# A change to a kernel

A Trainium2 kernel in Tile for eight cores. Each change is traced through the code before it is run; then its result is given, and at the end why.

## The inputs

From the reference program:

~~~python
kernel_name = 'mk_hybrid_d1_jaxref_r8_a8eea0'
~~~

The reference program's inputs, by name, type and shape, before any split over the cores:

~~~text
L0_attn_a_x: bfloat16 [1, 2048, 128]
L0_attn_a_Wq: bfloat16 [128, 128]
L0_attn_a_bq: bfloat16 [128]
L0_attn_a_Wk: bfloat16 [128, 8]
L0_attn_a_bk: bfloat16 [8]
L0_attn_a_Wv: bfloat16 [128, 8]
L0_attn_a_bv: bfloat16 [8]
L0_attn_a_Wo: bfloat16 [128, 128]
L0_attn_a_bo: bfloat16 [128]
L0_attn_b_W_toP: bfloat16 [128, 64]
L0_attn_b_W_U: bfloat16 [128, 64, 4]
L0_attn_b_W_F: bfloat16 [128, 64]
L0_attn_b_W_V: bfloat16 [64, 4]
L0_attn_b_W_lam: bfloat16 [64, 64]
L0_attn_b_B_mat: bfloat16 [64, 64]
L0_attn_b_C_mat: bfloat16 [64, 64]
L0_attn_b_W_fromP: bfloat16 [64, 128]
L0_ffn_sim_matrix: bfloat16 [128, 16]
L0_ffn_gates: bfloat16 [16]
L0_ffn_q_proj: bfloat16 [16, 128, 128]
L0_ffn_k_proj: bfloat16 [16, 128, 128]
L0_ffn_v_proj: bfloat16 [16, 128, 128]
L0_ffn_o_proj: bfloat16 [16, 128, 128]
~~~

## The kernel

This version passes the check below. Parts that the changes do not touch are left out, as marked.

~~~python
import numpy as np
import ml_dtypes
import concourse.bass as bass
import concourse.tile as tile
from concourse import mybir
from concourse.kernels.custom_comms.mesh import tile_mesh_allgather_device
F32 = mybir.dt.float32
F32R = mybir.dt.float32r
F16 = mybir.dt.float16
BF = mybir.dt.bfloat16
ALU = mybir.AluOpType
ACTF = mybir.ActivationFunctionType
AX = mybir.AxisListType
GROUPS = [list(range(8))]
T, D, NB = 2048, 128, 16
E = 16
def input_shard_spec():
    return {}
def _tables():
    bf = ml_dtypes.bfloat16
    half = 4
    theta = (10000.0 ** (-np.arange(half, dtype=np.float32) / half)).astype(np.float32)
# ... lines 23 to 44 left out
    return c(idf), c(csz), c(cb), c(mk.astype(bf))
def rev(ap):
    dims = [list(d) for d in ap.ap]
    st, n = dims[-1]
    dims[-1] = [-st, n]
    return bass.AP(ap.tensor, ap.offset + st * (n - 1), dims)
def bc(ap, shape):
    return ap.to_broadcast(list(shape))
def exact(tc, I, out, tabs):
    nc = tc.nc
    V, S, PE, SP = nc.vector, nc.scalar, nc.tensor, nc.sync
    cf_d, csz_d, mk_d = tabs
    from contextlib import ExitStack
    with ExitStack() as es:
        cp = es.enter_context(tc.sbuf_pool(name="x_const", bufs=1))
        wk = es.enter_context(tc.sbuf_pool(name="x_work", bufs=1))
        pp = es.enter_context(tc.psum_pool(name="x_ps", bufs=1))
        def load(src, shape, name, stage=True):
            t = cp.tile(list(shape), F32, name="x_" + name)
            if not stage:
                SP.dma_start(out=t[:], in_=src)
                return t
            b = wk.tile(list(shape), BF, name="xb_" + name, tag="xb", bufs=2)
            SP.dma_start(out=b[:], in_=src)
            V.tensor_copy(out=t[:], in_=b[:])
            return t
        X = load(I["attn_a_x"][0, :, :].rearrange("(b p) c -> p b c", p=128), (128, NB, 128), "x")
        idf = load(cf_d[:, :], (128, 128), "idf", False)
        cs = load(csz_d[:, 8:24, :], (128, NB, 8), "cs", False)
        ops = pp.tile([128, 2048], F32, name="x_big", tag="S")
        band = cp.tile([128, 31, 128], BF, name="x_band")
        tri = wk.tile([128, 128], BF, name="x_tri")
        trf = wk.tile([128, 128], F32, name="x_trf")
        SP.dma_start(out=tri[:], in_=mk_d[:, 0, 7, :])
        V.tensor_copy(out=trf[:], in_=tri[:])
# ... lines 80 to 82 left out
        V.tensor_scalar(out=band[:, 15, :], in0=ops[:, 0:128], scalar1=0.5, scalar2=-3.0e38, op0=ALU.is_lt, op1=ALU.mult)
        c = cp.tile([128, 4], F32, name="x_eps")
        V.memset(c[:, 0:1], 1e-5)
        V.memset(c[:, 1:2], 1e-12)
        ind = cp.tile([128, 16], F32, name="x_ind")
        V.tensor_reduce(out=ind[:], in_=idf[:].rearrange("p (h d) -> p h d", d=8), axis=AX.X, op=ALU.add)
        def sqrt_inv(o, v, bias, scale=1.0):
            S.activation(out=o, in_=v, func=ACTF.Ln, scale=scale, bias=bias)
            S.activation(out=o, in_=o, func=ACTF.Exp, scale=-0.5)
        def norm(b):
            xb = wk.tile([128, 128], F32, name="x_xb")
            V.tensor_copy(out=xb[:].unsqueeze(1), in_=X[:, bass.ds(b, 1), :])
            s6 = wk.tile([128, 6], F32, name="x_s6")
            mv = wk.tile([128, 2], F32, name="x_mv")
            V.bn_stats(out=s6[:], in_=xb[:])
            V.bn_aggr(out=mv[:], in_=s6[:])
            sqrt_inv(mv[:, 1:2], mv[:, 1:2], c[:, 0:1])
            xn = wk.tile([128, 128], F32, name="x_xn")
            V.tensor_scalar(out=xn[:], in0=xb[:], scalar1=mv[:, 0:1], scalar2=mv[:, 1:2], op0=ALU.subtract, op1=ALU.mult)
            return xb, xn, tr(xn[:], "x_xnT")
        def tr(src, name):
            t_ps = pp.tile([128, 512], F32, name="x_t", tag="T", bufs=2)
            PE.transpose(t_ps[:, 0:128], src, idf[:])
            t = wk.tile([128, 128], F32, name=name)
            V.tensor_copy(out=t[:], in_=t_ps[:, 0:128])
            return t
        def softmax_av(qT, KT, Vv, width, scale, b):
            for j in range(4):
                PE.matmul(ops[:, j * 512:(j + 1) * 512], lhsT=qT, rhs=KT[:, j * 512:(j + 1) * 512], start=True, stop=True)
            P = wk.tile([128, NB, 128], F32, name="x_P")
# ... lines 113 to 116 left out
            m = wk.tile([128, 2], F32, name="x_m")
            V.tensor_reduce(out=m[:, 0:1], in_=P2, axis=AX.X, op=ALU.max)
            V.tensor_scalar(out=m[:, 1:2], in0=m[:, 0:1], scalar1=-1.0, scalar2=None, op0=ALU.mult)
            l = wk.tile([128, 1], F32, name="x_l")
            S.activation(out=P2, in_=P2, func=ACTF.Exp, bias=m[:, 1:2], accum_out=l[:])
            V.reciprocal(out=l[:], in_=l[:])
            PT = wk.tile([128, NB, 128], F32, name="x_PT")
            for j in range(4):
                t_ps = pp.tile([128, 512], F32, name="x_t4", tag="T", bufs=2)
# ... lines 126 to 128 left out
            o_ps = pp.tile([128, 512], F32, name="x_o", tag="O")
            for j in range(NB):
                PE.matmul(o_ps[:, 0:width], lhsT=PT[:, j, :], rhs=Vv[:, j, :], start=(j == 0), stop=(j == NB - 1))
            o = wk.tile([128, 128], F32, name="x_ob")
            V.tensor_scalar(out=o[:, 0:width], in0=o_ps[:, 0:width], scalar1=l[:], scalar2=None, op0=ALU.mult)
            return o
        def mm(lhsT, rhs, n, rows=128):
            p = pp.tile([128, 512], F32, name="x_w", tag="W")
            PE.matmul(p[0:rows, 0:n], lhsT=lhsT, rhs=rhs, start=True, stop=True)
            return p[0:rows, 0:n]
        with ExitStack() as st:
            ap_ = st.enter_context(tc.sbuf_pool(name="x_att", bufs=1))
            Wb = ap_.tile([128, 272], BF, name="x_Wb")
            W = ap_.tile([128, 272], F32, name="x_W")
            bb = ap_.tile([128, 272], BF, name="x_bb")
            bi = ap_.tile([128, 272], F32, name="x_bi")
# ... lines 145 to 149 left out
            Qa = ap_.tile([128, NB, 128], F32, name="x_Qa")
            KTa = ap_.tile([128, 2048], F32, name="x_KTa")
            Va = ap_.tile([128, NB, 8], F32, name="x_Va")
            with tc.For_i(0, NB, 1) as b:
                _, _, xnT = norm(b)
                r = wk.tile([128, 18, 8], F32, name="x_r")
                V.tensor_tensor(out=r[:].rearrange("p a b -> p (a b)"), in0=mm(xnT[:], W[:, 0:144], 144), in1=bi[:, 0:144], op=ALU.add)
                rr = wk.tile([128, 2, 17, 4], F32, name="x_rr")
                cb_ = wk.tile([128, 1, 8], F32, name="x_cb")
# ... lines 159 to 165 left out
                k16 = wk.tile([128, 16, 8], F32, name="x_k16")
# ... lines 167 to 169 left out
            with tc.For_i(0, NB, 1) as b:
                qb = wk.tile([128, 128], F32, name="x_qb")
                V.tensor_copy(out=qb[:].unsqueeze(1), in_=Qa[:, bass.ds(b, 1), :])
                qT = tr(qb[:], "x_qT")
                ob = wk.tile([128, 128], F32, name="x_oa")
                with tc.For_i(0, 16, 1) as h:
                    qh = wk.tile([128, 128], F32, name="x_qh")
# ... lines 177 to 180 left out
                y = wk.tile([128, 128], F32, name="x_y")
                V.tensor_tensor(out=y[:], in0=mm(oT[:], W[:, 144:272], 128), in1=bi[:, 144:272], op=ALU.add)
                V.tensor_tensor(out=X[:, bass.ds(b, 1), :], in0=X[:, bass.ds(b, 1), :], in1=y[:].unsqueeze(1), op=ALU.add)
        def ffn():
            with ExitStack() as st:
                fp = st.enter_context(tc.sbuf_pool(name="x_ffn", bufs=1))
                Wf = {}
                for nm in "qkvo":
                    Wf[nm] = fp.tile([128, E, 128], F32, name="x_W" + nm)
                    b_ = wk.tile([128, E, 128], BF, name="xb_p", tag="xb", bufs=2)
                    SP.dma_start(out=b_[:], in_=I["ffn_%s_proj" % nm][:, :, :].rearrange("e c h -> c e h"))
                    V.tensor_copy(out=Wf[nm][:], in_=b_[:])
                simb = fp.tile([128, E], BF, name="x_simb")
                gb = fp.tile([128, E], BF, name="x_gb")
                SP.dma_start(out=simb[:], in_=I["ffn_sim_matrix"][:, :])
                SP.dma_start(out=gb[:], in_=bc(I["ffn_gates"][:].unsqueeze(0), (128, E)))
                simf = fp.tile([128, E], F32, name="x_simf")
                sq = fp.tile([128, E], F32, name="x_sq")
                sg = fp.tile([128, E], F32, name="x_sg")
                ones = fp.tile([128, 128], F32, name="x_ones")
# ... lines 201 to 208 left out
                QTf = fp.tile([128, 2048], F32, name="x_QTf")
                KTf = fp.tile([128, 2048], F32, name="x_KTf")
                Vf = fp.tile([128, NB, 128], F32, name="x_Vf")
                RWf = fp.tile([128, NB, E], F32, name="x_RWf")
                with tc.For_i(0, NB, 1) as b:
                    _, xn, xnT = norm(b)
                    xq = wk.tile([128, 128], F32, name="x_sqr")
                    ri = wk.tile([128, 4], F32, name="x_ri")
# ... lines 217 to 219 left out
                    lg = wk.tile([128, E], F32, name="x_lg")
                    V.scalar_tensor_tensor(out=lg[:], in0=mm(xnT[:], simf[:], E), scalar=ri[:, 0:1], in1=sg[:], op0=ALU.mult, op1=ALU.subtract)
                    m8 = wk.tile([128, 8], F32, name="x_m8")
# ... lines 223 to 226 left out
                    ex = wk.tile([128, E], F32, name="x_ex")
                    S.activation(out=ex[:], in_=lg[:], func=ACTF.Exp, bias=ri[:, 1:2])
                    tm = wk.tile([128, E], F32, name="x_tm")
# ... lines 230 to 232 left out
                    rw = wk.tile([128, E], F32, name="x_rw")
# ... lines 234 to 237 left out
                    acc = wk.tile([128, 3, 128], F32, name="x_acc")
                    V.memset(acc[:], 0.0)
                    for e in range(E):
                        p = pp.tile([128, 512], F32, name="x_p3", tag="W")
# ... lines 242 to 249 left out
                with tc.For_i(0, NB, 1) as b:
                    qT = wk.tile([128, 128], F32, name="x_qT2")
# ... lines 252 to 254 left out
                    rw = wk.tile([128, 1, E], F32, name="x_rw2")
                    V.tensor_copy(out=rw[:], in_=RWf[:, bass.ds(b, 1), :])
                    y = wk.tile([128, 128], F32, name="x_y2")
# ... lines 258 to 263 left out
        with ExitStack() as st:
            sp_ = st.enter_context(tc.sbuf_pool(name="x_ssm", bufs=1))
            def ld(src, shape, name):
                t = sp_.tile(list(shape), F32, name="x_" + name)
                b_ = wk.tile(list(shape), BF, name="xb_" + name, tag="xb", bufs=2)
                SP.dma_start(out=b_[:], in_=src)
                V.tensor_copy(out=t[:], in_=b_[:])
                return t
            Wt = ld(I["attn_b_W_toP"][:, :], (128, 64), "toP")
            WF = ld(I["attn_b_W_F"][:, :], (128, 64), "WF")
            U = ld(I["attn_b_W_U"][:, :, :].rearrange("d p a -> d (p a)"), (128, 256), "U")
# ... lines 275 to 280 left out
            us = sp_.tile([128, 64], F32, name="x_us")
            V.tensor_reduce(out=us[:], in_=U[:].rearrange("d (p a) -> d p a", a=4), axis=AX.X, op=ALU.add)
            V.tensor_tensor(out=Wt[:], in0=Wt[:], in1=us[:], op=ALU.add)
            car = sp_.tile([64, 1], F32, name="x_car")
            V.memset(car[:], 0.0)
            def sigm(src, name):
                g = wk.tile([64, 128], F32, name=name)
                V.tensor_scalar(out=g[:], in0=src, scalar1=-80.0, scalar2=None, op0=ALU.max)
                S.activation(out=g[:], in_=g[:], func=ACTF.Exp, scale=-1.0)
                V.tensor_scalar(out=g[:], in0=g[:], scalar1=1.0, scalar2=None, op0=ALU.add)
                V.reciprocal(out=g[:], in_=g[:])
                return g
            with tc.For_i(0, NB, 1) as b:
                xb, _, xnT = norm(b)
                t = wk.tile([64, 128], F32, name="x_tt")
# ... lines 296 to 298 left out
                s = wk.tile([64, 128], F32, name="x_s")
# ... lines 300 to 302 left out
                y = wk.tile([128, 128], F32, name="x_y3")
# ... lines 304 to 306 left out
        Xb = cp.tile([128, NB, 128], BF, name="x_Xb")
        V.tensor_copy(out=Xb[:], in_=X[:])
        SP.dma_start(out=out[0, :, :].rearrange("(b p) c -> p b c", p=128), in_=Xb[:])
def kernel(tc, ins, outs):
    nc = tc.nc
    V, S, G, PE, SP = nc.vector, nc.scalar, nc.gpsimd, nc.tensor, nc.sync
    out = outs[0]
    I = {k.replace("L0_", ""): v for k, v in ins.items()}
# ... lines 315 to 322 left out
    total = gpool.tile([1, 1], mybir.dt.int32, name="total")
    es = ExitStack()
    with es:
        cp = es.enter_context(tc.sbuf_pool(name="const", bufs=1))
        wk = es.enter_context(tc.sbuf_pool(name="work", bufs=2))
        one = es.enter_context(tc.sbuf_pool(name="one", bufs=1))
# ... lines 329 to 331 left out
        xo = cp.tile([128, 2, 128], BF, name="xo")
        x_sb = cp.tile([128, NB, 128], BF, name="x_sb")
        cb = cp.tile([128, 384], BF, name="cb")
        Wraw = cp.tile([128, 212], BF, name="Wraw")
        bia = cp.tile([128, 356], BF, name="bia")
        csz = cp.tile([128, 24, 8], F32, name="csz")
        identf_t = cp.tile([128, 128], F32, name="identf")
        S.preload_act_table_set("natural_log_exp_and_others")
        S.dma_start(out=cb[:], in_=cb_d[:, :])
        S.dma_start(out=Wraw[:, 20:148], in_=I["attn_a_Wq"][:, :])
        S.dma_start(out=Wraw[:, 0:8], in_=I["attn_a_Wk"][:, :])
# ... lines 343 to 349 left out
        sim = cp.tile([128, E], BF, name="sim")
        SP.dma_start(out=sim[:], in_=I["ffn_sim_matrix"][:, :])
        ET = mybir.EngineType
# ... lines 353 to 356 left out
        identf = identf_t[:]
        cenf = cp.tile([128, 128], F32, name="cenf")
# ... lines 359 to 361 left out
        Wo = cp.tile([128, 128], BF, name="Wo")
        WU = cp.tile([128, 64, 4], BF, name="WU")
        WV = cp.tile([128, 256], BF, name="WV")
        WtF = cp.tile([128, 128], BF, name="WtF")
        W64 = cp.tile([64, 64 + 64 + 64 + 128], BF, name="W64")
        hot = cp.tile([128, 16], F32, name="hot")
        lamB = cp.tile([128, 128], BF, name="lamB")
        G.memset(lamB[:], 0.0)
        mask = cp.tile([128, 2, 8, 128], BF, name="mask")
        Wp = {}
        for nm in ("q", "k", "v", "o"):
            Wp[nm] = cp.tile([128, E, 128], BF, name="Wp_" + nm)
        def warmer(pool, tag="warm"):
            w = pool.tile([128, 512], F32, name="warm", tag=tag)
            def run(n):
                for _ in range(n):
                    PE.matmul(w[:], lhsT=ident, rhs=x_sb[:, 0:4, :].rearrange("p a b -> p (a b)"), start=True, stop=True)
            return run
        eps = cp.tile([128, 4], F32, name="eps")
        ones_b = cp.tile([128, 128], BF, name="ones_b")
        ones_f = cp.tile([128, 128], F32, name="ones_f")
        QTOK = cp.tile([128, 16, 64], BF, name="QTOK")
        KZ = cp.tile([128, 25, 64], BF, name="KZ")
        VZ = cp.tile([128, 24, 34], F32R, name="VZ")
        KT = cp.tile([128, 9, 128], BF, name="KT")
        KT2 = cp.tile([128, 9, 128], BF, name="KT2")
        QT = cp.tile([128, 1024], BF, name="QT")
# ... lines 389 to 401 left out
        pS = psA.enter_context(tc.psum_pool(name="pS", bufs=2))
        pO = psA.enter_context(tc.psum_pool(name="pO", bufs=1))
        xT = cp.tile([128, NB, 128], BF, name="xT")
        st = cp.tile([128, NB, 6], F32, name="st")
        Wc_ps = pS.tile([128, 1024], F32, name="Wc_ps", tag="S")
        Wc = cp.tile([128, 212], BF, name="Wc")
        Wl = cp.tile([128, 212], BF, name="Wl")
        Wcf = cp.tile([128, 212], F32, name="Wcf")
        for i in range(4):
            xT_ps = pO.tile([128, 1024], BF, name="xT_ps%d" % i, tag="o%d" % i)
# ... lines 412 to 426 left out
        d1 = cp.tile([128, NB], F32, name="d1")
        d2 = cp.tile([128, NB], F32, name="d2")
        rz = cp.tile([128, 24], F32, name="rz")
        V.tensor_tensor(out=d1[:], in0=st[:, :, 1], in1=st[:, :, 4], op=ALU.subtract)
        V.tensor_tensor(out=d2[:], in0=st[:, :, 2], in1=st[:, :, 5], op=ALU.add)
        V.scalar_tensor_tensor(out=d1[:], in0=d1[:], scalar=32.0, in1=d1[:], op0=ALU.mult, op1=ALU.mult)
        V.tensor_tensor(out=d2[:], in0=d2[:], in1=d1[:], op=ALU.add)
        S.activation(out=d1[:], in_=d2[:], func=ACTF.Ln, scale=1.0 / 128.0, bias=eps[:, 0:1])
        S.activation(out=rz[:, 8:24], in_=d1[:], func=ACTF.Exp, scale=-0.5)
        S.activation(out=rz[:, 0:8], in_=rev(d1[:, 0:8]), func=ACTF.Exp, scale=-0.5)
        kv_ps = pS.tile([128, 1024], F32, name="kv_ps", tag="S")
        kv3 = kv_ps[:, 0:480].rearrange("p (b c) -> p b c", c=20)
        first = list(range(8, 20)) + list(range(8))
# ... lines 440 to 443 left out
        xTo = cp.tile([128, 2, 128], BF, name="xTo")
        for k in range(2):
            V.tensor_copy(out=xTo[:, k:k + 1, :], in_=xT[:, bass.ds(offs[k], 1), :])
        rso = cp.tile([128, 2], F32, name="rso")
        cso = cp.tile([128, 2, 8], F32, name="cso")
# ... lines 449 to 453 left out
        q_ps = pO.tile([128, 512], F32, name="q_ps", tag="o1")
# ... lines 455 to 459 left out
        simf = cp.tile([128, E], F32, name="simf")
        sim2 = cp.tile([128, E], F32, name="sim2")
        simn = cp.tile([128, E], F32, name="simn")
        simc = cp.tile([128, E], F32, name="simc")
# ... lines 464 to 468 left out
        ss_ps = pO.tile([128, 512], F32, name="ss_ps", tag="o3")
        PE.matmul(ss_ps[:, 0:E], lhsT=ones_f[:], rhs=sim2[:], start=True, stop=True)
        warm_up(7)
        kv = cp.tile([128, 24, 12], F32, name="kv")
        vz = cp.tile([128, 24, 8], F32, name="vz")
        qn = cp.tile([128, 2, 192], F32, name="qn")
        qt = cp.tile([128, 2, 2, 16, 4], F32, name="qt")
        kr = cp.tile([128, 24, 2, 4], F32, name="kr")
        Vw = cp.tile([128, 17, 34], F32R, name="Vw")
        Vd = cp.tile([128, 2, 34], F32R, name="Vd")
        q0 = qn[:, :, 0:128].rearrange("p k (h d) -> p k h d", d=8)
        qr0 = qn[:, :, 128:192].rearrange("p k (h d) -> p k h d", d=4)
        def qsb(k):
            V.scalar_tensor_tensor(out=qn[:, k, :], in0=q_ps[:, k * 192:(k + 1) * 192], scalar=rso[:, k:k + 1], in1=bia[:, 20:212], op0=ALU.mult, op1=ALU.add)
        V.tensor_tensor(out=kv[:], in0=kv3[:, :, 0:12], in1=bc(rz[:].unsqueeze(2), (128, 24, 12)), op=ALU.mult)
        S.copy(out=vz[:], in_=kv3[:, :, 12:20])
        S.activation(out=sim2[:], in_=ss_ps[:, 0:E], func=ACTF.Ln, bias=eps[:, 1:2])
        S.activation(out=sim2[:], in_=sim2[:], func=ACTF.Exp, scale=-0.5)
        V.tensor_tensor(out=kv[:], in0=kv[:], in1=bc(bia[:, 0:12].unsqueeze(1), (128, 24, 12)), op=ALU.add)
        qsb(0)
        V.tensor_tensor(out=kr[:, :, 0, :], in0=kv[:, :, 0:4], in1=csz[:, :, 0:4], op=ALU.mult)
        V.tensor_tensor(out=kr[:, :, 1, :], in0=kv[:, :, 8:12], in1=csz[:, :, 4:8], op=ALU.mult)
        qsb(1)
        V.tensor_tensor(out=kv[:, :, 0:4], in0=kr[:, :, 0, :], in1=kr[:, :, 1, :], op=ALU.add)
        V.tensor_tensor(out=qt[:, 0], in0=q0[:, :, :, 0:4], in1=bc(cso[:, :, 0:4].unsqueeze(2), (128, 2, 16, 4)), op=ALU.mult)
        V.tensor_tensor(out=qt[:, 1], in0=qr0, in1=bc(cso[:, :, 4:8].unsqueeze(2), (128, 2, 16, 4)), op=ALU.mult)
# ... lines 495 to 500 left out
        V.tensor_tensor(out=q0[:, :, :, 0:4], in0=qt[:, 0], in1=qt[:, 1], op=ALU.add)
# ... lines 502 to 505 left out
        kx = cp.tile([64, 64], BF, name="kx")
# ... lines 507 to 511 left out
        G.tensor_tensor(out=simn[:], in0=simf[:], in1=sim2[:], op=ALU.mult)
        G.tensor_scalar(out=cenf[:], in0=identf, scalar1=-1.0 / 128.0, scalar2=None, op0=ALU.add)
        for a, b, c in ((0, 8, 0), (8, 24, 17)):
            G.tensor_copy(out=VZ[:, a:b, c:c + 8], in_=vz[:, a:b, :])
            G.tensor_tensor(out=VZ[:, a:b, c + 8:c + 16], in0=vz[:, a:b, :], in1=VZ[:, a:b, c:c + 8].bitcast(F32), op=ALU.subtract)
        G.tensor_copy(out=Vw[:], in_=VZ[:, bass.ds(7 - pid, 17), :])
        for h in range(2):
            G.tensor_copy(out=Vd[0:64, h, :], in_=Vw[64 * h:64 * h + 64, 0, :])
            G.tensor_copy(out=Vd[64:128, h, :], in_=Vw[64 * h:64 * h + 64, 16, :])
        PE.matmul(ss_ps[:, 64:64 + E], lhsT=cenf[:], rhs=simn[:], start=True, stop=True)
        V.tensor_copy(out=simc[:], in_=ss_ps[:, 64:64 + E])
        kt_ps = [pS.tile([128, 1024], F32, name="kt_ps%d" % i, tag="S") for i in range(2)]
        kt3 = [t[:].bitcast(BF)[:, 0:640].rearrange("p (g c) -> p g c", c=128) for t in kt_ps]
        npid = pidP * (-1)
        for g in range(9):
            PE.transpose(kt3[0][:, g, :] if g < 4 else kt3[1][:, g - 4, :], KZ[:, bass.ds(npid + (7 + 2 * g), 2), :].rearrange("p a b -> p (a b)"), ident)
        S.copy(out=KT[:, 0:4, :], in_=kt3[0][:, 0:4, :])
        S.copy(out=KT[:, 4:9, :], in_=kt3[1][:, 0:5, :])
        QT3 = QT[:].rearrange("p (n c) -> p n c", c=128)
        for c in range(2):
            qt_ps = pO.tile([128, 1024], BF, name="qt_ps%d" % c, tag="o%d" % c)
# ... lines 533 to 537 left out
        kt2_ps = pO.tile([128, 1024], BF, name="kt2_ps", tag="o3")
# ... lines 539 to 541 left out
        V.tensor_copy(out=kx[:], in_=KT[0:64, 0, 64:128])
        V.tensor_copy(out=KT[0:64, 0, 64:128], in_=KT[0:64, 8, 0:64])
        V.tensor_copy(out=KT[0:64, 8, 0:64], in_=kx[:])
        V.tensor_copy(out=KT[64:128, 8, :], in_=KT[0:64, 8, :])
        V.tensor_copy(out=KT2[:, 1:9, :], in_=kt23[:])
        V.tensor_copy(out=KT2[64:128, 8, :], in_=KT[0:64, 0, :])
# ... lines 548 to 565 left out
        units = [(t, g, c) for c in range(2) for t, g in [(0, g) for g in (1, 2, 0, 3, 4, 5, 6, 7, 8)] + [(1, g) for g in (8, 1, 2, 3, 4, 5, 6, 7)]]
        pend = []
        oS = cp.tile([34, 2048], F32, name="oS")
        O_t = {}
        navs = {}
        def evac(c, cp_):
            for i in range(2):
                cp_(out=oS[:, (2 * i + c) * 512:(2 * i + c + 1) * 512], in_=O_t[c, i, 0][0:34, :])
            for i in range(2):
                o = oS[:, (2 * i + c) * 512:(2 * i + c + 1) * 512]
                V.tensor_tensor(out=o, in0=o, in1=O_t[c, i, 1][0:34, :], op=ALU.add)
        def flush(n):
            while len(pend) > n:
                P, t, g, c = pend.pop(0)
                if (c, 0, 0) not in O_t:
                    if c:
                        evac(0, V.tensor_copy)
                    for i in range(2):
                        for j in range(2):
                            O_t[c, i, j] = pO.tile([128, 512], F32, name="O%d%d%d" % (c, i, j), tag="o%d" % (2 * i + j))
                            navs[c, i, j] = 0
                half = (t, g) == (0, 8)
                for i in range(2):
                    sl_ = 2 * g + i - t
                    lhsT = Vd[:, 1, :] if half else Vw[:, sl_, :] if sl_ % 16 else Vd[:, 0, :]
                    for j in range(2):
                        rows = slice(64 * j, 64 * j + 64)
                        navs[c, i, j] += 1
                        o = O_t[c, i, j][0:34, :]
                        if half:
                            o = o.rearrange("p (a b) -> p a b", b=128)[:, :, 64:128]
                        rhs = P[rows, i, 0:256].rearrange("p (a b) -> p a b", b=64) if half else P[rows, i, :]
                        PE.matmul(o, lhsT=lhsT[rows], rhs=rhs, start=navs[c, i, j] == 1, stop=navs[c, i, j] == 17, skip_group_check=True)
        sg = cp.tile([128, E], F32, name="sg")
        Y = cp.tile([128, 64, 4], F32, name="Y")
        Weff = cp.tile([128, 64], F32, name="Weff")
        W64f = cp.tile([64, 320], F32, name="W64f")
        WuF = cp.tile([128, 128], F32, name="WuF")
        Wtf = cp.tile([128, 128], F32, name="Wtf")
        WCF = cp.tile([128, 128], F32, name="WCF")
        lamF = cp.tile([128, 128], F32, name="lamF")
        sel = cp.tile([128, 2, 64], F32, name="sel")
        WT = cp.tile([64, 192], F32, name="WT")
        Wof = cp.tile([128, 128], F32, name="Wof")
        xob = cp.tile([128, 2, 128], F32, name="xob")
        identh_t = cp.tile([128, 128], F16, name="identh")
        identh = identh_t[:]
        big = cp.tile([128, 2, 8], F32, name="big")
        G.memset(big[:], 3.0e38)
        rwT = cp.tile([128, 256], BF, name="rwT")
        G.memset(rwT[:], 0.0)
        zz = cp.tile([128, 128], F32, name="zz")
        G.memset(zz[:], 0.0)
        G.tensor_copy(out=sel[:], in_=bc(identf[:, 0:64].unsqueeze(1), (128, 2, 64)))
        for idx, (t, g, c) in enumerate(units):
            s_ps = pS.tile([128, 1024], F32, name="s_ps", tag="S")
            half = (t, g) == (0, 8)
            n = 256 if half else 512
            for i in range(2):
                rows = slice(64 * i, 64 * i + 64)
                PE.matmul(s_ps[:, 512 * i:512 * i + n], lhsT=(KT2 if t else KT)[rows, g, :],
                          rhs=QT3[rows, 4 * c:4 * c + 4, 64:128] if half else QT[rows, c * 512:(c + 1) * 512], start=True, stop=True)
            P = wk.tile([128, 2, 512], F32R, name="P", bufs=6)
            S.activation(out=P[:, :, 0:n], in_=s_ps[:].rearrange("p (a b) -> p a b", b=512)[:, :, 0:n], func=ACTF.Exp, scale=scA)
            if half or (t, g) in ((0, 0), (1, 8)):
                for i in range(2) if half else (t,):
                    w = 64 if half else 128
                    Pm = P[:, i, 0:n].rearrange("p (a b) -> p a b", b=w)
                    V.tensor_tensor(out=Pm, in0=Pm.bitcast(F32), in1=bc(tri64[:, 0:w].unsqueeze(1), (128, 4, w)), op=ALU.mult)
            pend.append((P, t, g, c))
            flush(2)
            if idx == 12:
                S.activation(out=sg[:], in_=bia[:, 340:356], func=ACTF.Exp, scale=-1.0)
                V.tensor_scalar(out=sg[:], in0=sg[:], scalar1=1.0, scalar2=None, op0=ALU.add)
# ... lines 640 to 649 left out
        flush(0)
        evac(1, S.copy)
        LA = cp.tile([128, 34], F32, name="LA")
        lA = LA[:, 0:32].rearrange("p (h k) -> p h k", k=2)
        rl = cp.tile([128, 16, 2], F32, name="rl")
        oM = cp.tile([128, 16, 2, 8], F32, name="oM")
        oN = cp.tile([128, 2, 16, 8], F32, name="oN")
        oT = cp.tile([128, 256], F32, name="oT")
        oN5 = oN[:].rearrange("p k (g i) d -> p i g k d", i=2)
        for i in range(2):
            ot_ps = pS.tile([128, 1024], F32, name="ot_ps", tag="S")
            ot3 = ot_ps[:, 0:512].rearrange("p (h c) -> p h c", c=64)
            for g in range(8):
                PE.transpose(ot3[:, g, 0:34], oS[:, (8 * i + g) * 128:(8 * i + g + 1) * 128], identf[0:34, 0:34])
            ot4 = ot3[:, :, 0:34].rearrange("p h (k c) -> p h k c", k=2)
            hs = slice(8 * i, 8 * i + 8)
            V.reciprocal(out=rl[:, hs], in_=ot4[:, :, :, 16])
            V.tensor_reduce(out=oM[:, hs], in_=ot4[:, :, :, 0:16].rearrange("p h k (c d) -> p h k d c", c=2), axis=AX.X, op=ALU.add)
            V.tensor_tensor(out=oN5[:, i], in0=oM[:, hs], in1=bc(rl[:, hs].unsqueeze(3), (128, 8, 2, 8)), op=ALU.mult)
            S.copy(out=lA[:, hs], in_=ot4[:, :, :, 16])
        warm_up = warmer(pO, "o2")
        warm_up(4)
        for k in range(2):
            oT_ps = pO.tile([128, 512], F32, name="oT_ps%d" % k, tag="o%d" % k)
            PE.transpose(oT_ps[:, 0:128], oN[:, k].rearrange("p a b -> p (a b)"), identf)
            S.copy(out=oT[:, k * 128:(k + 1) * 128], in_=oT_ps[:, 0:128])
        warm_up(1)
        x1 = cp.tile([128, 2, 128], F32, name="x1")
        for k in range(2):
            pr_ps = pO.tile([128, 512], F32, name="pr_ps%d" % k, tag="o%d" % k)
# ... lines 680 to 684 left out
        ENG = {mybir.EngineType.DVE, mybir.EngineType.PE, mybir.EngineType.Activation}
        def stats(xin, l2):
            s6 = wk.tile([128, 2, 6], F32, name="s6")
            mv = wk.tile([128, 2, 2], F32, name="mv")
# ... lines 689 to 692 left out
            lnv = wk.tile([128, 2], F32, name="lnv")
            rs = wk.tile([128, 2], F32, name="rs")
            riv = None
            if l2:
                lnw = wk.tile([128, 2], F32, name="lnw")
                riv = wk.tile([128, 2], F32, name="riv")
# ... lines 699 to 704 left out
        def ffn(xin, xout, L, M, li, after=None):
            st_ = ExitStack()
            with st_:
# ... lines 708 to 710 left out
                xrT = wk.tile([128, 256], F32, name="xrT")
                for k in range(2):
                    sl = slice(k * 128, (k + 1) * 128)
                    xr_ps = pp.tile([128, 512], F32, name="xr_ps%d" % k, tag="b%d" % k)
                    PE.transpose(xr_ps[:, 0:128], xin[:, k, :], identf)
                    S.copy(out=xrT[:, sl], in_=xr_ps[:, 0:128])
                warm_up(1)
                lg_ps = pp.tile([128, 512], F32, name="lg_ps", tag="b2")
                for k in range(2):
                    PE.matmul(lg_ps[:, k * 16:(k + 1) * 16], lhsT=xrT[:, k * 128:(k + 1) * 128], rhs=simc[:], start=True, stop=True)
                if li == 1:
                    wt_ps = pp.tile([128, 512], F32, name="wt_ps", tag="rb", bufs=4)
                    PE.transpose(wt_ps[0:64, 0:128], Weff[:], identf)
                    PE.transpose(wt_ps[0:64, 128:192], W64f[:, 128:192], identf[0:64, 0:64])
                warm_up(2 if li == 1 else 6)
                rs, riv, mv = stats(xin, True)
                if li == 1:
                    S.copy(out=WT[:], in_=wt_ps[0:64, 0:192])
                    wf_ps = pp.tile([128, 512], F32, name="wf_ps", tag="rb", bufs=4)
# ... lines 730 to 734 left out
                lg = wk.tile([128, 2, 16], F32, name="lg")
# ... lines 736 to 738 left out
                m8 = wk.tile([128, 2, 8], F32, name="m8")
                for k in range(2):
                    V.max(out=m8[:, k, :], in_=lg[:, k, :])
                npm = wk.tile([128, 2], F32, name="npm")
                V.tensor_scalar(out=npm[:], in0=m8[:, :, 0], scalar1=0.0, scalar2=-1.0, op0=ALU.max, op1=ALU.mult)
                V.tensor_copy(out=big[:, :, 0:2], in_=m8[:, :, 0:2])
                ex = wk.tile([128, 2, 16], F32, name="ex")
# ... lines 746 to 751 left out
                ia = wk.tile([128, 2], F32, name="ia")
                V.tensor_scalar(out=ia[:], in0=m8[:, :, 0], scalar1=0.0, scalar2=None, op0=ALU.is_le)
                rep = wk.tile([128, 2, 16], F32, name="rep")
                for k in range(2):
                    V.match_replace(out=rep[:, k, :], in_to_replace=big[:, k, :], in_values=lg[:, k, :], imm_value=-3.0e38)
                tm = wk.tile([128, 2, 16], F32, name="tm")
                V.tensor_tensor(out=tm[:], in0=rep[:], in1=lg[:], op=ALU.not_equal)
                pe_ = wk.tile([128, 2, 16], F32, name="pe_")
                V.scalar_tensor_tensor(out=pe_[:], in0=lg[:], scalar=0.0, in1=ex[:], op0=ALU.is_gt, op1=ALU.mult)
                val = wk.tile([128, 2, 16], F32, name="val")
                sm = wk.tile([128, 2], F32, name="sm")
# ... lines 763 to 766 left out
                rw = wk.tile([128, 2, 16], BF, name="rw")
                V.tensor_tensor(out=rw[:], in0=val[:], in1=bc(sm[:].unsqueeze(2), (128, 2, 16)), op=ALU.mult)
                rt_ps = pp.tile([128, 1024], BF, name="rt_ps", tag="b0")
# ... lines 770 to 772 left out
                xn = wk.tile([128, 2, 128], F16, name="xn")
                xt_ps = pp.tile([128, 1024], F16, name="xt_ps", tag="b1")
                xtb = wk.tile([128, 256], F16, name="xtb")
# ... lines 776 to 780 left out
                RW = wk.tile([128, E, 256], F16, name="RW", bufs=1)
                xs = wk.tile([128, E, 256], F16, name="xs", bufs=1)
                k_ps = pp.tile([128, 512], F32, name="k_ps", tag="b2")
                v_ps = pp.tile([128, 512], F32, name="v_ps", tag="b0")
                q_ps = pp.tile([128, 512], F32, name="q_ps", tag="b1")
                kst = wk.tile([128, 256], F16, name="kst")
                vst = wk.tile([128, 2, 128], F16, name="vst")
                qst = wk.tile([128, 256], F16, name="qst")
                Kall = wk.tile([128, 8, 256], F16, name="Kall", bufs=1)
                Vall = wk.tile([128, 8, 2, 128], F16, name="Vall", bufs=1)
                rbs = {}
                def spread(g):
                    rb = pp.tile([128, 512], F32, name="rb", tag="rb", bufs=4)
                    for j in range(2):
                        PE.matmul(rb[:, j * 256:(j + 1) * 256], lhsT=bc(ident[:, 2 * g + j:2 * g + j + 1], (128, 128)), rhs=rwT[:],
                                  start=True, stop=True)
                    rbs[g] = rb[:].rearrange("p (a b) -> p a b", b=256)
                def keep(g):
                    S.copy(out=RW[:, 2 * g:2 * g + 2, :], in_=rbs[g])
                def scale(g, direct=False, eng=V):
                    gs = slice(2 * g, 2 * g + 2)
                    eng.tensor_tensor(out=xs[:, gs, :], in0=rbs[g] if direct else RW[:, gs, :],
                                      in1=bc(xtb[:].unsqueeze(1), (128, 2, 256)), op=ALU.mult)
                done = []
                def kproj(g):
                    for e in (2 * g, 2 * g + 1):
                        PE.matmul(k_ps[:, 0:256], lhsT=Wp["k"][:, e, :], rhs=xs[:, e, :], start=not done, stop=len(done) == 15)
                        done.append(e)
# ... lines 809 to 843 left out
            with st_:
                st_.enter_context(tc.manual_schedule(engines=ENG))
                pp = st_.enter_context(tc.psum_pool(name="ffa_ps%d" % li, bufs=1, reuse_waits="tile"))
                PA = wk.tile([128, 8, 256], BF, name="PA", bufs=1)
                PB = wk.tile([128, 8, 128], BF, name="PB", bufs=1)
                scF = float(1.0 / np.sqrt(128.0))
                o_ps = pp.tile([128, 512], F32, name="o_ps", tag="o")
                l_ps = pp.tile([128, 512], F32, name="l_ps", tag="l")
# ... lines 852 to 854 left out
                for g in range(4):
                    sa = pp.tile([128, 512], F32, name="sa", tag="sa%d" % g)
                    sa3 = sa[:].rearrange("p (a b) -> p a b", b=256)
                    for j in range(2):
                        R = 2 * g + j
# ... lines 860 to 862 left out
                for g in range(2):
                    sb = pp.tile([128, 512], F32, name="sb", tag="sb%d" % g)
                    sb3 = sb[:].rearrange("p (a b) -> p a b", b=128)
                    for j in range(4):
                        R = 4 * g + j
# ... lines 868 to 872 left out
                aoT = wk.tile([128, 256], BF, name="aoT")
# ... lines 874 to 881 left out
                as_ = wk.tile([128, E, 256], BF, name="as_", bufs=1)
                y_ps = [pp.tile([128, 512], F32, name="y_ps%d" % k, tag="sa%d" % k) for k in range(2)]
                rlf = wk.tile([128, 2], F32, name="rlf")
# ... lines 885 to 898 left out
        x2 = cp.tile([128, 2, 128], F32, name="x2")
        L1 = LA[:, 32:34]
        L2 = cp.tile([128, 2], F32, name="L2")
        M1 = cp.tile([128, 3], F32, name="M1")
        M2 = cp.tile([128, 3], F32, name="M2")
        ffn(x1, x2, L1, M1, 1)
        num = cp.tile([128, 4], F32, name="num")
        def in_range(L, M, n, a):
            t = wk.tile([128, n], F32, name="rg%d" % a)
            V.tensor_scalar(out=t[:], in0=L, scalar1=2.0 ** -90, scalar2=None, op0=ALU.is_gt)
            V.scalar_tensor_tensor(out=t[:], in0=L, scalar=2.0 ** 90, in1=t[:], op0=ALU.is_lt, op1=ALU.mult, accum_out=num[:, a:a + 1])
            t2 = wk.tile([128, 3], F32, name="rm%d" % a)
            V.tensor_scalar(out=t2[:], in0=M, scalar1=6.0e4, scalar2=0.0, op0=ALU.is_lt, op1=ALU.add, accum_out=num[:, a + 1:a + 2])
        x3 = cp.tile([128, 2, 128], F32, name="x3")
        st_ = ExitStack()
        with st_:
# ... lines 915 to 917 left out
            xn = wk.tile([128, 2, 128], F32, name="xnb")
            warm_up = warmer(pp)
            warm_up(9)
            xt = wk.tile([128, 256], F32, name="xts")
            F_ps = pp.tile([128, 512], F32, name="F_ps", tag="F")
            u_ps = pp.tile([128, 512], F32, name="u_ps", tag="u")
            for k in range(2):
                sl = slice(k * 128, (k + 1) * 128)
                V.tensor_scalar(out=xn[:, k, :], in0=x2[:, k, :], scalar1=mv[:, k, 0:1], scalar2=rs[:, k:k + 1], op0=ALU.subtract, op1=ALU.mult)
                xt_ps = pp.tile([128, 512], F32, name="xts_ps%d" % k, tag="a%d" % k)
# ... lines 928 to 934 left out
            h_ps = [pp.tile([128, 512], F32, name="h_ps%d" % k, tag="h%d" % k) for k in range(2)]
            def sigm(out, z, nm_):
                t = wk.tile([128, 128], F32, name=nm_)
                S.activation(out=t[:], in_=z, func=ACTF.Exp, scale=-1.0)
                S.activation(out=t[:], in_=t[:], func=ACTF.Ln, bias=eps[:, 3:4])
                S.activation(out=out, in_=t[:], func=ACTF.Exp, scale=-1.0)
            Fg = wk.tile([128, 128], F32, name="Fg")
            sigm(Fg[:], F_ps[:, 0:128], "f1")
            z_ps = pp.tile([128, 512], F32, name="z_ps", tag="F")
# ... lines 944 to 947 left out
            lam = wk.tile([128, 128], F32, name="lam")
            sigm(lam[:], z_ps[:, 0:128], "f2")
            PS = wk.tile([128, 2, 128], F32, name="PS")
            ends = wk.tile([128, 2], F32, name="ends")
# ... lines 952 to 954 left out
            eall = wk.tile([128, 8, 2], F32, name="eall")
# ... lines 956 to 960 left out
            pz = wk.tile([128, 2, 16], F32, name="pz")
            V.memset(pz[0:64, :, 8:16], 0.0)
            car = wk.tile([128, 17], F32, name="car")
            V.memset(car[:, 0:1], 0.0)
            V.tensor_copy(out=pz[64:128, :, 8:16], in_=rev(eall[64:128].rearrange("p r a -> p a r")))
            e_ps = pp.tile([128, 512], F32, name="e_ps", tag="a0")
# ... lines 967 to 970 left out
            co = wk.tile([128, 1], F32, name="co")
            hot_ = wk.tile([128, 16], F32, name="hot_")
            V.scalar_tensor_tensor(out=hot_[:], in0=car[:, 0:16], scalar=1.0, in1=hot[:], op0=ALU.mult, op1=ALU.mult, accum_out=co[:])
            cb2 = wk.tile([128, 128], F32, name="cb2")
# ... lines 975 to 980 left out
        x4g = cp.tile([128, 258], BF, name="x4g")
        V.memset(x4g[:, 257:258], 0.0)
        x4 = x4g[:, 0:256].rearrange("p (k c) -> p k c", c=128)
        def finish_range():
            in_range(L2[:], M2[:], 2, 2)
            with nc.allow_low_precision("a count of at most 42"):
                V.tensor_reduce(out=x4g[:, 256:257], in_=num[:], axis=AX.X, op=ALU.add)
        ffn(x3, x4, L2[:], M2, 2, finish_range)
        fing = cp.tile([128, 8, 258], BF, name="fing")
# ... lines 990 to 998 left out
        S.dma_start(out=ov[:, 8:16, :], in_=hi)
        with tc.psum_pool(name="cnt_ps", bufs=1) as pp:
            c8 = cp.tile([128, 1], F32, name="c8")
            V.tensor_reduce(out=c8[:], in_=fing[:, :, 256], axis=AX.X, op=ALU.add)
            c_ps = pp.tile([1, 512], F32, name="c_ps")
# ... lines 1004 to 1010 left out
~~~

## The check

Each version is built for the chip and then run in the instruction-level simulator with its race detector on. The run must end, and the outputs must be finite and agree with the reference within bounds. A version can fail by a data race, a semaphore race, a deadlock, NaN or inf, wrong values, a read of memory that it has not written, or a refusal by the build. The simulator fills memory that was never written with NaN and refuses most reads of bytes that still belong to an earlier tile. Tile gives a tile its slot at its first write; tiles of one tag take their slots in the order in which the code first writes them, while other ready work may be reordered; a deadlock over slots is found when the kernel is built.

## Change 1, to the kernel above

~~~diff
--- before.py
+++ after.py
@@ -568,18 +568,15 @@
         oS = cp.tile([34, 2048], F32, name="oS")
         O_t = {}
         navs = {}
-        def evac(c, cp_):
+        def evac(c):
             for i in range(2):
-                cp_(out=oS[:, (2 * i + c) * 512:(2 * i + c + 1) * 512], in_=O_t[c, i, 0][0:34, :])
-            for i in range(2):
-                o = oS[:, (2 * i + c) * 512:(2 * i + c + 1) * 512]
-                V.tensor_tensor(out=o, in0=o, in1=O_t[c, i, 1][0:34, :], op=ALU.add)
+                V.tensor_tensor(out=oS[:, (2 * i + c) * 512:(2 * i + c + 1) * 512], in0=O_t[c, i, 0][0:34, :], in1=O_t[c, i, 1][0:34, :], op=ALU.add)
         def flush(n):
             while len(pend) > n:
                 P, t, g, c = pend.pop(0)
                 if (c, 0, 0) not in O_t:
                     if c:
-                        evac(0, V.tensor_copy)
+                        evac(0)
                     for i in range(2):
                         for j in range(2):
                             O_t[c, i, j] = pO.tile([128, 512], F32, name="O%d%d%d" % (c, i, j), tag="o%d" % (2 * i + j))
@@ -625,7 +622,7 @@
                 rows = slice(64 * i, 64 * i + 64)
                 PE.matmul(s_ps[:, 512 * i:512 * i + n], lhsT=(KT2 if t else KT)[rows, g, :],
                           rhs=QT3[rows, 4 * c:4 * c + 4, 64:128] if half else QT[rows, c * 512:(c + 1) * 512], start=True, stop=True)
-            P = wk.tile([128, 2, 512], F32R, name="P", bufs=6)
+            P = wk.tile([128, 2, 512], F32R, name="P", bufs=8)
             S.activation(out=P[:, :, 0:n], in_=s_ps[:].rearrange("p (a b) -> p a b", b=512)[:, :, 0:n], func=ACTF.Exp, scale=scA)
             if half or (t, g) in ((0, 0), (1, 8)):
                 for i in range(2) if half else (t,):
@@ -633,7 +630,7 @@
                     Pm = P[:, i, 0:n].rearrange("p (a b) -> p a b", b=w)
                     V.tensor_tensor(out=Pm, in0=Pm.bitcast(F32), in1=bc(tri64[:, 0:w].unsqueeze(1), (128, 4, w)), op=ALU.mult)
             pend.append((P, t, g, c))
-            flush(2)
+            flush(2 if idx < 17 else 4 if idx < 24 else 3 if idx < 28 else 2)
             if idx == 12:
                 S.activation(out=sg[:], in_=bia[:, 340:356], func=ACTF.Exp, scale=-1.0)
                 V.tensor_scalar(out=sg[:], in0=sg[:], scalar1=1.0, scalar2=None, op0=ALU.add)
@@ -648,7 +645,7 @@
                 V.tensor_tensor(out=xob[:], in0=xo[:], in1=bc(bia[:, 212:340].unsqueeze(1), (128, 2, 128)), op=ALU.add)
                 V.tensor_copy(out=identh, in_=ident)
         flush(0)
-        evac(1, S.copy)
+        evac(1)
         LA = cp.tile([128, 34], F32, name="LA")
         lA = LA[:, 0:32].rearrange("p (h k) -> p h k", k=2)
         rl = cp.tile([128, 16, 2], F32, name="rl")
~~~

### Trace

1. Hunks in diff order.
 - `evac(c, cp_)` becomes `evac(c)`. The copy loop and the add loop merge into one `V.tensor_tensor` per `i`. Its `in0` is `O_t[c, i, 0][0:34, :]`, its `in1` is `O_t[c, i, 1][0:34, :]`, and its output is 512 columns of `oS`. Pool `pO`, tags `o0` to `o3`.
 - The call in `flush`: `evac(0, V.tensor_copy)` becomes `evac(0)`.
 - `P`: `bufs=6` becomes `bufs=8`, in pool `wk`, with its own tag.
 - `flush(2)` becomes a depth of 2, 4, 3 or 2 by `idx`; it touches `pend`, `P` and the `O_t` tiles.
 - The final `evac(1, S.copy)` becomes `evac(1)`.

2. Column indices of the new `evac`. For c=0, i=0 gives columns 0:512 and i=1 gives 1024:1536. For c=1 they are 512:1024 and 1536:2048. Together these are the 2048 columns of `oS`, each written once, on partitions 0 to 33. Source and output are both 34 by 512. The old code covered the same ranges, so no column stays unwritten before `PE.transpose(ot3[:, g, 0:34], oS[...])`.

3. Legality of the operands of the merged instruction. The tiles come from `O_t[c, i, j] = pO.tile([128, 512], F32, ...)`, and `pO = psA.enter_context(tc.psum_pool(name="pO", bufs=1))`. Both `in0` and `in1` are therefore PSUM tensors. They are full streams of 512 elements, not `[P, 1]` pointer scalars. Tags are `"o%d" % (2 * i + j)`, so for i=0 they lie in `o0` and `o1`, two different 2 KiB banks; for i=1 in `o2` and `o3`.

4. Question: may the Vector engine take two tensor inputs from PSUM? The Trainium skill, on the PSUM page, says a VectorE instruction may take at most one such input. Given two, the second is read as zeros on trn2 with no error from the chip. The exceptions there are pointer scalars and the `MATCH_VALUE_LOAD` pairs, and `tensor_tensor` is neither. The removed code respected the limit: `cp_` first moved the j=0 tile to `oS` in SBUF, and the add then had one SBUF input (`in0=o`) and one PSUM input. The new line breaks the operand rule on all four executions.

5. What that costs in value if the instruction is let through as the chip treats it. In `flush`, `rows = slice(64 * j, 64 * j + 64)` splits each unit's 128 contraction rows. j=0 sums rows 0 to 63 and j=1 sums rows 64 to 127. With `in1` as zeros, `oS` holds only the lower half of the keys in both numerator (partitions 0 to 15 of each group of 17) and denominator (partition 16 of each group). The ratio after `V.reciprocal(out=rl[:, hs], ...)` is finite but is attention over half the keys. The page describes the chip and does not state what the builder does with such an operand. An illegal operand stops the kernel if the builder checks it; otherwise the values go wrong.

6. Schedule of the new depths. `units` has 17 entries per c, 34 in all; idx 0 to 16 have c=0. After idx 16, `flush(2)` leaves units 15 and 16. idx 17 makes three pending and depth 4 pops none. idx 18 makes four and pops none. idx 19 makes five and pops 15. idx 20 pops 16. idx 21 pops 17, the first with c=1, so `evac(0)` runs there. By then units 0 to 16 have all been popped, so every c=0 matmul is written in the code before `evac(0)`.
 - idx 24 has five pending and depth 3, so it pops 20 and 21. idx 25 to 27 pop one each. idx 28 has four pending and depth 2, so it pops 25 and 26. idx 29 to 33 pop one each; after idx 33, units 32 and 33 remain and `flush(0)` pops them.
 - No unit is lost or popped twice.

7. Accumulation counts. Each unit adds one matmul per (i, j), so `navs[c, i, j]` reaches 17 for each c. `start=navs[c, i, j] == 1` falls on unit 0 and unit 17, and `stop` on units 16 and 33. Unit 0 and unit 17 are both (0, 1), which is not the `half` unit, so the opening matmul covers all 512 columns. The changed depth moves only when they issue, not their order.

8. Slots of `P`. At most five tiles are pending at the end of an append, before the pops. A pop writes the reading matmuls before the next `P` is first written. Eight slots exceed the five live tiles, so a new `P` never needs a slot whose reader is written later in the code. Six would have sufficed too. One slot is 2 × 512 × 4 = 4096 bytes per partition, so growth is 8192 bytes; the total cannot be formed because several pools and lines are left out.

9. Slots of `pO`. The c=1 `O_t` tiles share tags `o0` to `o3`, `bufs=1`, with the c=0 tiles. `evac(0)` is called before the loop that creates them, and their first write is the `PE.matmul` of unit 17 further down. That write waits for the release of the c=0 tile, which depends on the Vector read in `evac(0)`. That read waits only for matmuls of units 0 to 16. No cycle arises.
 - `s_ps` has two slots under tag `S`. Each is read by the `Exp` activation of its own trip, independent of `pend`, so a deeper `pend` does not hold PSUM.

10. The last `evac(1)`. It moves the former ScalarE copies onto the Vector engine as the same two-PSUM-input add. The next users are the `PE.transpose` reads of `oS`, ordered behind it by the tile dependency. The later `warmer(pO, "o2")` and `oT_ps%d` tiles reuse the tags after those reads. No unordered pair appears, but the illegal operand recurs.

11. Weighing. The deeper flush, the extra `P` slots and the `O_t` reuse all close. One fault stands, certain on every schedule: `V.tensor_tensor(..., in0=O_t[c, i, 0][0:34, :], in1=O_t[c, i, 1][0:34, :], ...)` gives VectorE two PSUM tensors, which the hardware rule does not allow. The earliest place it can be met is the operand check when the kernel is built, at the `evac(0)` of idx 21. Should it slip through there, the half-sum of step 5 would give wrong finite values. The forecast is a refusal by the build, with wrong values second.

Verdict before the run: the build refuses it (chance of passing: 10 in 100).

### Result

The version was refused by the build.

~~~text
AssertionError: tensor_tensor: in0 and in1 cannot both be in PSUM; an instruction reads at most one non-scalar input from PSUM (copy one to SBUF first)
~~~

## Trying a fix

Steps 3 and 4 already found this fault. The message's in0 and in1 are the tiles O_t[c, i, 0] and O_t[c, i, 1], both from the PSUM pool pO, in the one tensor_tensor that the change put into evac; the limit of one input covers both calls, evac(0) and evac(1).

~~~diff
--- before.py
+++ after.py
@@ -571,5 +571,7 @@
         def evac(c):
             for i in range(2):
-                V.tensor_tensor(out=oS[:, (2 * i + c) * 512:(2 * i + c + 1) * 512], in0=O_t[c, i, 0][0:34, :], in1=O_t[c, i, 1][0:34, :], op=ALU.add)
+                o = oS[:, (2 * i + c) * 512:(2 * i + c + 1) * 512]
+                V.tensor_copy(out=o, in_=O_t[c, i, 0][0:34, :])
+                V.tensor_tensor(out=o, in0=o, in1=O_t[c, i, 1][0:34, :], op=ALU.add)
         def flush(n):
             while len(pend) > n:
~~~

The copy puts one addend in oS, so the add has one SBUF and one PSUM input, both starting at partition 0. The c=1 matmuls still wait for these reads. The deeper flush and the eight P slots stay. The open risk is space: two more P slots add 8192 bytes per partition, a total that the left-out lines hide, and the refusal may have come before that count. The rest closes, so a pass is likely. Chance of passing: 83 in 100.

The patched version passed the check.

The run confirms that one copy and one add with a single PSUM input pass the check, together with the new flush depths and eight `P` slots; it was not run on a chip. No part was tested alone. The patch cures the fault. It gives up the merged two-PSUM add and keeps the evacuation wholly on the Vector engine. Both calls share `evac`, so no other place needs mending.

## Why change 1 failed

The deciding rule is in the message, and the Trainium skill's PSUM page states the same limit: a VectorE instruction takes at most one non-scalar input from PSUM. Before the change, `cp_` first moved the j=0 tile into `oS` in SBUF, so the add read `in0=o` from SBUF and only its `in1` from PSUM.

On a chip. The build refuses this version, so no program exists and nothing reaches a chip.

The trace in hindsight. The forecast was right, and for the right cause. Step 4 decided it, on the one-PSUM-input rule; step 3 supplied the fact that both operands are full PSUM streams.

One detail of step 5 is inexact: through `Vd`, rows 0 to 63 carry all 128 keys of slot 0 of `Vw` and none of slot 16, so j=0 is the lower half of the keys only for the other slots.

Step 5 left open whether the builder checks such an operand. The result settles that it does, so the half-key sum was not run. The first run stopped at this refusal, so it did not test the conclusions of steps 6 to 10 on depths, slots and ordering. The patched version kept those depths and slots and passed, which agrees with steps 6 to 9, though no run tested them one by one. Step 8 left the space total open because of left-out lines; that pass shows that the 8192 bytes more per partition fit.

To carry over. When a PSUM copy and the operation after it are merged into one Vector instruction, such as a `tensor_tensor`, check the memory of all its tensor inputs: at most one non-scalar input may come from PSUM.
